# A change to a kernel

A Trainium2 kernel in raw Bass. Each change is traced through the code before it is run; then its result is given, and at the end why.

## The inputs

From the reference program:

~~~python
kernel_name = 'mk_macaron_d1_jaxref_r4_f9b17d'
~~~

The reference program's inputs, by name, type and shape:

~~~text
L0_attn_x: float32 [4, 512, 512]
L0_attn_Wq: float32 [2048, 512]
L0_attn_Wk: float32 [2048, 512]
L0_attn_Wv: float32 [2048, 512]
L0_attn_Wa: float32 [2048, 512]
L0_attn_ba: float32 [2048]
L0_attn_Wb: float32 [16, 512]
L0_attn_bb: float32 [16]
L0_attn_qconv_w: float32 [2048, 4]
L0_attn_qconv_b: float32 [2048]
L0_attn_kconv_w: float32 [2048, 4]
L0_attn_kconv_b: float32 [2048]
L0_attn_vconv_w: float32 [2048, 4]
L0_attn_vconv_b: float32 [2048]
L0_attn_Wg: float32 [2048, 512]
L0_attn_Wo: float32 [512, 2048]
L0_attn_ln_w: float32 [128]
L0_attn_ln_b: float32 [128]
L0_ffn_lut: float32 [16]
L0_ffn_gate_idx: int32 [1376, 512]
L0_ffn_up_idx: int32 [1376, 512]
L0_ffn_down_idx: int32 [512, 1376]
~~~

## The kernel

This version passes the check below. Parts that the changes do not touch are left out, as marked.

~~~python
from contextlib import ExitStack
import concourse.bass as bass
from concourse import mybir
F32 = mybir.dt.float32
BF16 = mybir.dt.bfloat16
I32 = mybir.dt.int32
ALU = mybir.AluOpType
ACT = mybir.ActivationFunctionType
AX = mybir.AxisListType
P = 128
B, T, HID = 4, 512, 512
TOK = B * T
H, D, K = 16, 128, 4
C = H * D
N = B * H
INTER, LUT = 1376, 16
KH = HID // P
# ... lines 18 to 23 left out
S2 = 1.0 / D
CH = 16
SUP = 64
CPS = SUP // CH
NCH = T // CH
DH = 64
NP = N * D // DH
SBLK = 512
NSB = N * D // SBLK
NPB = SBLK // D
def mid(ap, axis, n):
    a = ap.unsqueeze(axis)
    shape = list(a.shape)
    shape[axis] = n
    return a.broadcast_to(shape)
class Steps:
    def __init__(self, sem, per, turn):
        self.sem, self.per, self.turn, self.n = sem, per, turn, 0
    def mark(self, ins):
        ins.then_inc(self.sem, 1)
        self.n += 1
        return self.n
# ... lines 46 to 49 left out
class Space:
    def __init__(self, nc, ctx, tag):
        self.nc, self.ctx, self.tag = nc, ctx, tag
    def sb(self, name, shape, dt=F32):
        return self.ctx.enter_context(self.nc.sbuf_tensor(f"{self.tag}_{name}", shape, dt))
    def ps(self, name, n=1, shape=(P, 512), dt=F32):
        t = [self.ctx.enter_context(self.nc.psum_tensor(f"{self.tag}_{name}{j}", list(shape), dt)) for j in range(n)]
        return t if n > 1 else t[0]
    def sem(self, name):
        return self.ctx.enter_context(self.nc.semaphore(f"{self.tag}_{name}"))
    def sems(self, name, n):
        return [self.sem(f"{name}{j}") for j in range(n)]
# ... lines 62 to 66 left out
def dequantise(nc, wg, wu, wd, lut, gate_idx, up_idx, down_idx, wg_d, wu_d, wd_d):
    with ExitStack() as ctx:
        sp_ = Space(nc, ctx, "dq")
        idx = [sp_.sb(f"idx{j}", [P, KH * INTER + P], I32) for j in range(2)]
        lut_sb = sp_.sb("lut", [P, LUT])
# ... lines 72 to 74 left out
        idx_in = sp_.sems("idx_in", 3)
# ... lines 76 to 81 left out
        pieces = [(m, idx[m % 2][:, j * INTER:(j + 1) * INTER], w[:, j, :])
                  for m, w in ((0, wg), (1, wu)) for j in range(KH)]
        wdf = wd[:, :, :].rearrange("p a h -> p (a h)")
# ... lines 85 to 88 left out
        def _(sp):
            sp.dma_start(lut_sb[:, :], lut.rearrange("(o k) -> o k", o=1).broadcast_to([P, LUT])).then_inc(lut_in, 16)
            sp.dma_start(idx[0][:, 0:KH * INTER].rearrange("p (k o) -> p k o", k=KH),
                         gate_idx.rearrange("(k p) o -> p k o", p=P)).then_inc(idx_in[0], 16)
            sp.dma_start(idx[1][:, 0:KH * INTER].rearrange("p (k o) -> p k o", k=KH),
                         up_idx.rearrange("(k p) o -> p k o", p=P)).then_inc(idx_in[1], 16)
            sp.wait_ge(cast_done, 4)
            sp.dma_start(idx[0][:, 0:(OT - 1) * HID].rearrange("p (a h) -> p a h", h=HID),
                         down_idx[0:(OT - 1) * P, :].rearrange("(a p) h -> p a h", p=P)).then_inc(idx_in[2], 16)
            sp.dma_start(idx[0][0:OLAST, (OT - 1) * HID:nd], down_idx[(OT - 1) * P:INTER, :]).then_inc(idx_in[2], 16)
            for m, (w, d) in enumerate(((wg, wg_d), (wu, wu_d), (wd, wd_d))):
# ... lines 100 to 117 left out
        def _(dve):
            dve.wait_ge(lut_in, 16)
            for n, (m, src, dst) in enumerate(pieces):
                w = src.shape[1]
                dve.wait_ge(cast_done, n + 1)
                for k in range(LUT):
# ... lines 124 to 126 left out
                    if k == 0:
                        dve.tensor_scalar(dst, hot[0][:, 0:w], lut_sb[:, 0:1], None, ALU.mult).then_inc(acc_done, 1)
                    else:
                        dve.wait_ge(acc_done, LUT * n + k)
                        dve.scalar_tensor_tensor(dst, hot[k % 2][:, 0:w], lut_sb[:, k:k + 1], dst,
                                                 ALU.mult, ALU.add).then_inc(acc_done, 1)
def ffn(nc, tag, wg, wu, wd, src, dst, load=None):
    with ExitStack() as ctx:
        s_ = Space(nc, ctx, tag)
# ... lines 136 to 141 left out
        st = s_.sb("st", [P, TT, 6])
# ... lines 143 to 150 left out
        pu = s_.ps("pu", 2)
        po = s_.ps("po", 2)
        w_in = s_.sem("w_in")
        ident_done = s_.sem("ident_done")
        half_done = s_.sem("half_done")
        x_in = s_.sems("x_in", 2)
        y_out = s_.sems("y_out", 2)
# ... lines 158 to 173 left out
        def _(sp):
            if load:
                for w, d in load:
                    sp.dma_start(w[:, :, :], d).then_inc(w_in, 16)
# ... lines 178 to 195 left out
        def _(pe):
            pe.sem_inc(tp_free, BANKS)
            pe.sem_inc(h_done, BANKS)
            pe.wait_ge(ident_done, 2)
            if load:
                pe.wait_ge(w_in, 16 * len(load))
            with pe.Fori(0, NBLK // 2) as i:
                for u in range(2):
# ... lines 204 to 211 left out
                    for o in range(OT):
# ... lines 213 to 215 left out
                        for k in range(KH):
                            last = pe.matmul(pg[bank][0:m, :], wg[:, k, o * P:o * P + m], xnT[:, k, :],
                                             start=(k == 0), stop=(k == KH - 1))
                        last.then_inc(gate_done, 1)
                        for k in range(KH):
                            last = pe.matmul(pu[bank][0:m, :], wu[:, k, o * P:o * P + m], xnT[:, k, :],
# ... lines 222 to 224 left out
                    for t in range(TT):
# ... lines 226 to 229 left out
                        for o in range(OT):
                            m = P if o < OT - 1 else OLAST
                            last = pe.matmul(po[t % 2][:, :], hT[0:m, o, t * P:(t + 1) * P], wd[0:m, o, :],
# ... lines 233 to 249 left out
        def _(dve):
            with dve.Fori(0, NBLK // 2) as i:
                for u in range(2):
# ... lines 253 to 255 left out
                    for t in range(TT):
                        n = steps.mark(dve.bn_stats(st[:, t, :], x[u][:, t, :]))
                    steps.wait(dve, n)
                    dve.memset(hold[:, :], 0.0)
                    for t in range(TT):
                        m = steps.mark(dve.bn_aggr(mv[:, t, :], st[:, t, :]))
                    steps.wait(dve, m)
                    steps.mark(dve.tensor_scalar(ve[:, :], mv[:, :, 1], EPS, None, ALU.add))
# ... lines 264 to 266 left out
                    for t in range(TT):
                        dve.tensor_scalar(xn[:, t, :], x[u][:, t, :], mv[:, t, 0:1], rstd[:, t:t + 1],
                                          ALU.subtract, ALU.mult).then_inc(xn_done, 1)
                    for o in range(OT):
# ... lines 271 to 275 left out
                        dve.tensor_tensor(hT[0:m, o, :], sil[bank][0:m, :], pu[bank][0:m, :], ALU.mult).then_inc(h_done, 1)
                    for t in range(TT):
                        dve.wait_ge(o_done, blk * TT + t + 1)
                        dve.wait_ge(y_out[u], i * 16)
                        dve.scalar_tensor_tensor(y[u][:, t, :], po[t % 2][:, :], 0.5, x[u][:, t, :],
                                                 ALU.mult, ALU.add).then_inc(y_done, 1)
def decays(nc, x1, xnT_d, a_d, beta_d, Wa, ba, Wb, bb):
    with ExitStack() as ctx:
        s_ = Space(nc, ctx, "dc")
# ... lines 285 to 287 left out
        st = s_.sb("st", [P, TT, 6])
# ... lines 289 to 304 left out
        x_in = s_.sems("x_in", 2)
        w_in = s_.sem("w_in")
        wa_in = s_.sems("wa_in", 2)
# ... lines 308 to 320 left out
        a_out = s_.sems("a_out", RA)
# ... lines 322 to 327 left out
        def _(sp):
            sp.dma_start(x[0][:, :, :], xv[0]).then_inc(x_in[0], 16)
            sp.dma_start(x[1][:, :, :], xv[1]).then_inc(x_in[1], 16)
            sp.dma_start(wb[:, :, :], Wb.rearrange("(k p) c -> p k c", p=P)).then_inc(w_in, 16)
            sp.dma_start(bab[:, :], ba.rearrange("(o c) -> o c", o=1).broadcast_to([P, C])).then_inc(w_in, 16)
            sp.dma_start(bbc[:, :], bb.rearrange("(c o) -> c o", o=1)).then_inc(w_in, 16)
# ... lines 334 to 341 left out
            bv = beta_d.rearrange("(b q) c t -> q b c t", b=B)
            for b in range(B):
                sp.dma_start(bv[:, b, :, 0:T], be[:, b]).then_inc(beta_out, 16)
            for cb in range(CB):
# ... lines 346 to 349 left out
                with sp.Fori(0, NT // RA) as j:
                    for r in range(RA):
                        sp.wait_ge(sig_done, j * RA + (cb * NT + r + 1))
                        sp.dma_start(a_d[r * P:(r + 1) * P, j, cb * BLK:(cb + 1) * BLK], sa[r][:, :])\
# ... lines 354 to 367 left out
        def _(pe):
            pe.sem_inc(tp_free, 2)
            pe.sem_inc(sum_done, 4)
# ... lines 371 to 379 left out
            pe.wait_ge(w_in, 48)
# ... lines 381 to 398 left out
        def _(act):
# ... lines 400 to 403 left out
            act.wait_ge(w_in, 48)
# ... lines 405 to 415 left out
        def _(dve):
            for blk in range(NBLK):
                steps = Steps(stats, 2 * TT + 1, blk)
                dve.wait_ge(x_in[blk % 2], (blk // 2 + 1) * 16)
                for t in range(TT):
                    n = steps.mark(dve.bn_stats(st[:, t, :], x[blk % 2][:, t, :]))
                steps.wait(dve, n)
                for t in range(TT):
                    m = steps.mark(dve.bn_aggr(mv[:, t, :], st[:, t, :]))
                steps.wait(dve, m)
                steps.mark(dve.tensor_scalar(ve[:, :], mv[:, :, 1], EPS, None, ALU.add))
# ... lines 427 to 430 left out
                for t in range(TT):
                    dve.tensor_scalar(xn[:, t, :], x[blk % 2][:, t, :], mv[:, t, 0:1], rstd[:, t:t + 1],
                                      ALU.subtract, ALU.mult).then_inc(xn_done, 1)
            dve.wait_ge(w_in, 48)
            for cb in range(CB):
                with dve.Fori(0, NT // RA) as j:
                    for r in range(RA):
                        dve.wait_ge(pa_done, j * RA + (cb * NT + r + 1))
                        dve.wait_ge(a_out[r], (j + cb * (NT // RA)) * 16)
                        dve.tensor_tensor(sa[r][:, :], pa[r][:, :], bab[:, cb * BLK:(cb + 1) * BLK], ALU.add)\
                           .then_inc(sum_done, 1)
def heads(nc, xnT_d, kq_d, kt_d, v_d, Wqkv, conv):
    with ExitStack() as ctx:
        s_ = Space(nc, ctx, "hd")
# ... lines 445 to 449 left out
        R = 4
# ... lines 451 to 458 left out
        w_in = s_.sems("w_in", 2)
# ... lines 460 to 468 left out
        kq_out = [s_.sems(f"kq_out{u}", B) for u in range(2)]
        t_out = s_.sems("t_out", R)
# ... lines 471 to 481 left out
        def _(sp):
            for b in range(B):
                sp.dma_start(xnT[:, :, b * T:(b + 1) * T], xnT_d[:, :, b * T:(b + 1) * T]).then_inc(x_in, 16)
            with sp.Fori(0, H // 2) as i:
                for n in range(NU + LAG_EV):
                    if n < NU and UNITS[n][1] == 2:
                        u, m, b = UNITS[n]
                        sp.wait_ge(silu_done, i * NU + n + 1)
                        sp.dma_start(kq_d[:, b * H + i * 2 + u, 0:T, :], kq[u][b][:, :, :]).then_inc(kq_out[u][b], 16)
                    if n - LAG_EV in nth:
# ... lines 492 to 494 left out
                        dst = (kt_d, v_d)[m][0:T, b, :].rearrange("(t p) c -> p t c", p=P)
                        sp.dma_start(dst[:, :, bass.ds((i * 2 + u) * D, D)], tr[j % R][:, :, :]).then_inc(t_out[j % R], 16)
            for b in range(B):
                for u in range(2):
                    sp.wait_ge(kq_out[u][b], 16 * (H // 2))
            for r in range(R):
                sp.wait_ge(t_out[r], 16 * (H // 2) * NTR // R)
        @block.gpsimd
        def _(pool):
            identity_step(pool, ident, ident_done)
            pool.dma_start(cw[:, :, :, :], conv.rearrange("h p m k -> p h m k")).then_inc(cw_in, 16)
            with pool.Fori(0, H // 2) as i:
                for u in range(2):
                    pool.wait_ge(proj_done, i * NU)
                    pool.dma_start(w[u][:, :, :, :], Wqkv[i * 2 + u]).then_inc(w_in[u], 16)
        @block.tensor
        def _(pe):
            pe.sem_inc(conv_done, R)
            pe.sem_inc(tr_free, 2)
            pe.wait_ge(ident_done, 2)
            pe.wait_ge(x_in, 16 * B)
            with pe.Fori(0, H // 2) as i:
                for n in range(NU):
                    u, m, b = UNITS[n]
                    if m == 0 and b == 0:
                        pe.wait_ge(w_in[u], (i + 1) * 16)
                    pe.wait_ge(conv_done, i * NU + n + 1)
                    for k in range(KH):
                        last = pe.matmul(pp[n % R][:, :], w[u][:, m, k, :], xnT[:, k, b * T:(b + 1) * T],
                                         start=(k == 0), stop=(k == KH - 1))
                    last.then_inc(proj_done, 1)
                    if n - LAG_TR in nth:
                        j = nth[n - LAG_TR]
                        pe.wait_ge(silu_done, i * NU + n - LAG_TR + 1)
                        pe.wait_ge(tr_free, i * NTR + j + 1)
                        for t in range(TT):
                            last = pe.transpose(pt[j % 2][:, t * P:(t + 1) * P],
                                                result(n - LAG_TR)[:, t * P:(t + 1) * P], ident[:, :])
                        last.then_inc(tr_done, 1)
        @block.scalar
        def _(act):
            act.wait_ge(cw_in, 16)
            def silu(i, n):
                u, m, b = UNITS[n]
                act.wait_ge(conv_done, i * NU + n + 1 + R)
                if m != 1:
                    act.wait_ge(kq_out[u][b], i * 16)
                else:
                    act.wait_ge(tr_done, i * NTR + (nth[n - 3 * B] + 1 if u else 0))
                act.activation(result(n), yr[n % R][:, :], ACT.Silu).then_inc(silu_done, 1)
            with act.Fori(0, H // 2) as i:
                for n in range(NU):
                    u, m, b = UNITS[n]
                    if m == 0 and b == 0:
                        act.wait_ge(conv_done, i * NU + R)
                        act.activation(cwh[u][:, :, :], cw[:, bass.ds(i * 2 + u, 1), :, :].rearrange("p o m k -> p (o m) k"),
                                       ACT.Copy).then_inc(cwh_done, 1)
                        act.wait_ge(cwh_done, i * 2 + u + 1)
                    act.wait_ge(proj_done, i * NU + n + 1)
                    act.activation(yr[n % R][:, :], pp[n % R][:, :], ACT.Identity,
                                   bias=cwh[u][:, m, K:K + 1], scale=cwh[u][:, m, K - 1:K]).then_inc(conv_open, 1)
                    if n >= 1:
                        silu(i, n - 1)
                    if n - LAG_EV in nth:
                        j = nth[n - LAG_EV]
                        act.wait_ge(tr_done, i * NTR + j + 1)
                        act.wait_ge(t_out[j % R], 16 * (i * (NTR // R) + j // R))
                        act.activation(tr[j % R][:, :, :].rearrange("p t c -> p (t c)"), pt[j % 2][:, :], ACT.Copy)\
                           .then_inc(tr_free, 1)
                silu(i, NU - 1)
        @block.vector
        def _(dve):
            with dve.Fori(0, H // 2) as i:
                for n in range(NU):
                    u, m, b = UNITS[n]
                    dve.wait_ge(conv_open, i * NU + n + 1)
                    y, p = yr[n % R], pp[n % R]
                    for j in range(1, K):
                        ins = dve.scalar_tensor_tensor(y[:, j:T], p[:, 0:T - j], cwh[u][:, m, K - 1 - j:K - j],
                                                       y[:, j:T], ALU.mult, ALU.add)
                        if j < K - 1:
                            ins.then_inc(taps, 1)
# ... lines 577 to 583 stand in the diff
        kq = [s_.sb(f"kq{j}", [P, N, SUP, 2]) for j in range(2)]
        HALF = N // 2
        kt = s_.sb("kt", [P, HALF, D])
        wt = s_.sb("wt", [P, HALF, D])
        za = s_.sb("za", [P, HALF, D])
        A3 = za[96:99, :, :].rearrange("p n d -> p (n d)").bitcast(BF16)
        gs = [s_.sb(f"gs{j}", [P, SBLK]) for j in range(2)]
        av = [s_.sb(f"a{j}", [P, CH, DH]) for j in range(2)]
# ... lines 592 to 598 stand in the diff
        Ac = s_.sb("Ac", [P, CH + 1, DH])
        nbA = s_.sb("nbA", [P, CH, DH])
        r1 = s_.sb("r1", [P, DH])
        a3p = s_.sb("a3p", [P, 3, DH], BF16)
        ones3 = s_.sb("ones3", [3 + 96, P], BF16)
        pA = s_.ps("pA", 2)
        pU = s_.ps("pU", 2)
        pz = s_.ps("pz", 2)
        pG = s_.ps("pG", 2)
        start = s_.sem("start")
        pad_done = s_.sem("pad_done")
        kq_in = s_.sems("kq_in", 2)
        kt_in = s_.sems("kt_in", 2)
        a_in = s_.sems("a_in", 2)
        g2_in = s_.sems("g2_in", 2)
        g_done = s_.sem("g_done")
        gs_done = s_.sem("gs_done")
# ... lines 616 to 622 stand in the diff
        o_out = s_.sem("o_out")
        step = s_.sem("step")
        w_in = s_.sems("w_in", 2)
        A_in = s_.sem("A_in")
        A_done = s_.sem("A_done")
        U_done = s_.sem("U_done")
        S_dec = s_.sem("S_dec")
        S_done = s_.sem("S_done")
        LOOP = 8
        TURNS = NCH // LOOP
        GB = N * SUP // SBLK
        GN = SBLK // SUP
        PREP = CH + 7
        STEP = 2 + 2 * (CH - 1) + 2 * CH
        gdv = g_d
        av_d = a_d.rearrange("t b (q d) -> (b q) t d", d=DH)
        vv_d = v_d.rearrange("t b (q d) -> (b q) t d", d=DH)
# ... lines 640 to 647 stand in the diff
            sp.dma_start(bt[u][:, :, :], beta_d[:, :, bass.ds(t0, CH)]).then_inc(a_in[u], 16)
        def load_kt(sp, u, t0):
            for hf in range(2):
                r = 32 * (2 * u + hf)
                sp.dma_start(kt[r:r + CH, :, :], ktv[bass.ds(t0, CH), hf * HALF:(hf + 1) * HALF, :]).then_inc(kt_in[u], 16)
        def load_g(sp, u, par, j):
            for half in range(2):
                for q in range(2):
                    src = gdv[par, j * CH:(j + 1) * CH, q, :, j * CH:(j + 1) * CH].rearrange("t n s -> n t s")
                    dst = g2[u][half:P:2, q:q + CH, 1 - q, :]
                    sp.dma_start(dst, src).then_inc(g2_in[u], 16)
        @block.sync
        def _(sp):
            sp.dma_start(kq[0][:, :, :, :], kq_d[:, :, 0:SUP, :]).then_inc(kq_in[0], 16)
            load_chunk(sp, 0, 0)
            load_kt(sp, 0, 0)
            sp.dma_start(kq_d[:, :, T:T + SUP, :], kq_d[:, :, 0:SUP, :]).then_inc(pad_done, 16)
            for d in (a_d, v_d, kt_d):
                sp.dma_start(d[T:T + CH], d[0:CH]).then_inc(pad_done, 16)
            sp.dma_start(beta_d[:, :, T:T + CH], beta_d[:, :, 0:CH]).then_inc(pad_done, 16)
            sp.wait_ge(pad_done, 80)
            for m in range(GB):
                sp.wait_ge(gs_done, m + 1)
                sp.dma_start(gdv[0, :, :, m * GN:(m + 1) * GN, :].rearrange("t q n s -> (t q) n s"),
                             gs[m % 2][:, :].rearrange("p (n s) -> p n s", s=SUP)).then_inc(gs_out[m % 2], 16)
            for m in range(2):
                sp.wait_ge(gs_out[m], 16 * GB // 2)
            load_g(sp, 0, 0, 0)
            with sp.Fori(0, TURNS) as i:
                for cc in range(LOOP):
                    c = i * LOOP + cc
                    u, nu, j = cc % 2, (cc + 1) % 2, cc % CPS
                    banks_before = i * (LOOP * NSB) + cc * NSB
                    t_next = i * (LOOP * CH) + (cc + 1) * CH
                    if j == 0:
                        par = (cc // CPS + 1) % 2
                        nxt = (i * 2 + cc // CPS + 1) * SUP
                        sp.wait_ge(z_done, banks_before)
                        sp.dma_start(kq[par][:, :, :, :], kq_d[:, :, bass.ds(nxt, SUP), :]).then_inc(kq_in[par], 16)
                    sp.wait_ge(step, c * STEP)
                    sp.wait_ge(S_done, banks_before)
                    load_chunk(sp, nu, t_next)
                    load_kt(sp, nu, t_next)
                    if j < CPS - 1:
                        load_g(sp, nu, cc // CPS, j + 1)
                    sp.wait_ge(prep, c * PREP + PREP)
                    for r in range(3):
                        sp.dma_start(A3[r:r + 1, :].rearrange("o (p d) -> o p d", d=DH), a3p[:, r, :]).then_inc(A_in, 16)
                    if j == 2:
                        par = (cc // CPS + 1) % 2
                        sup = i * 2 + cc // CPS + 1
                        for m in range(GB):
                            sp.wait_ge(gs_done, sup * GB + m + 1)
                            sp.dma_start(gdv[par, :, :, m * GN:(m + 1) * GN, :].rearrange("t q n s -> (t q) n s"),
                                         gs[m % 2][:, :].rearrange("p (n s) -> p n s", s=SUP)).then_inc(gs_out[m % 2], 16)
                    if j == 3:
                        for m in range(2):
# ... lines 705 to 714 stand in the diff
                for m in range(GB):
                    act.wait_ge(g_done, sup * GB + m + 1)
                    act.wait_ge(gs_out[m % 2], sup * (16 * GB // 2) + 16 * (m // 2))
                    act.activation(gs[m % 2][:, :], pG[m % 2][:, :], ACT.Copy).then_inc(gs_done, 1)
            g_banks(0)
            with act.Fori(0, TURNS) as i:
                for cc in range(LOOP):
                    c = i * LOOP + cc
                    if cc % CPS == 2:
                        g_banks(i * 2 + cc // CPS + 1)
# ... lines 725 to 742 stand in the diff
                for m in range(GB):
                    if m >= 2:
                        pe.wait_ge(gs_done, sup * GB + m - 1)
                    else:
                        pe.wait_ge(gs_done, sup * GB)
                    for n in range(GN):
                        x = kq[par][:, m * GN + n, :, :]
                        last = pe.matmul(pG[m % 2][:, n * SUP:(n + 1) * SUP], x.rearrange("p t a -> p (t a)"), x[:, :, 0],
                                         start=True, stop=True)
                    last.then_inc(g_done, 1)
            pe.wait_ge(kq_in[0], 16)
            g_banks(0, 0)
            pe.sem_inc(z_done, NSB)
            pe.wait_ge(start, 5)
            with pe.Fori(0, TURNS) as i:
                for cc in range(LOOP):
                    c = i * LOOP + cc
                    u = cc % 2
                    if cc % CPS == 2:
                        par = (cc // CPS + 1) % 2
                        pe.wait_ge(kq_in[par], (i + 1) * 16 + (16 if par == 0 else 0))
                        g_banks(i * 2 + cc // CPS + 1, par)
                    j1 = (cc + 1) % CPS
# ... lines 766 to 772 stand in the diff
                            pe.wait_ge(S_done, c * NSB + m - 1)
                        pe.matmul(pA[m % 2][:, :], ones3[96:99, :], A3[:, m * SBLK:(m + 1) * SBLK],
                                  start=True, stop=True).then_inc(A_done, 1)
                        for n in range(NPB):
                            nn = (m % (NSB // 2)) * NPB + n
                            r = 32 * (2 * u + hf)
                            last = pe.matmul(pU[m % 2][:, n * D:(n + 1) * D], kt[r:r + CH, nn, :], wt[r:r + CH, nn, :],
                                             start=True, stop=True)
                        last.then_inc(U_done, 1)
                    def project(m):
                        pe.wait_ge(S_done, c * NSB + m + 1)
                        if m >= 2:
                            pe.wait_ge(zs_done, (c + 1) * NSB + m - 1)
                        else:
                            pe.wait_ge(zs_done, (c + 1) * NSB)
                        for n in range(NPB):
                            nn = m * NPB + n
                            last = pe.matmul(pz[m % 2][0:32, n * D:(n + 1) * D],
                                             kq[par1][:, nn, j1 * CH:(j1 + 1) * CH, :].rearrange("p t a -> p (t a)"), S[:, nn, :],
                                             start=True, stop=True)
                        last.then_inc(z_done, 1)
                    for m in range(NSB + 2):
                        if m < NSB:
                            decay_update(m)
                        if m >= 2:
                            project(m - 2)
        @block.gpsimd
        def _(pool):
            pool.memset(ones3[96:99, :], 1.0).then_inc(start, 1)
            pool.wait_ge(start, 1)
            pool.memset(S[:, :, :], 0.0).then_inc(start, 1)
            pool.memset(z[:, :, :, :], 0.0).then_inc(start, 1)
# ... lines 805 to 811 stand in the diff
                one = Ac[:, 0, :]
                pool.wait_ge(a_in[u], uses * 48)
                st.mark(pool.tensor_tensor(vv[u][:, :, :], vv[u][:, :, :], mid(bt[u][:, 0, :], 2, DH), ALU.mult))
                for t in range(CH):
                    if t:
                        st.wait(pool, n)
                    n = st.mark(pool.tensor_tensor(Ac[:, t + 1, :], Ac[:, t, :], av[u][:, t, :], ALU.mult))
                st.wait(pool, n)
                st.mark(pool.tensor_tensor(nbA[:, :, :], Ac[:, 0:CH, :], mid(bt[u][:, 1, :], 2, DH), ALU.mult))
                n = st.mark(pool.tensor_tensor(a3p[:, 0, :], Ac[:, CH, :], one, ALU.mult))
                st.wait(pool, n)
                n = st.mark(pool.tensor_tensor(r1[:, :], Ac[:, CH, :], a3p[:, 0, :], ALU.subtract))
                st.wait(pool, n)
                n = st.mark(pool.tensor_tensor(a3p[:, 1, :], r1[:, :], one, ALU.mult))
                st.wait(pool, n)
                n = st.mark(pool.tensor_tensor(r1[:, :], r1[:, :], a3p[:, 1, :], ALU.subtract))
                st.wait(pool, n)
                st.mark(pool.tensor_tensor(a3p[:, 2, :], r1[:, :], one, ALU.mult))
                st.end()
            prepare(0, 0, 1)
            with pool.Fori(0, TURNS) as i:
# ... lines 833 to 852 stand in the diff
            pool.wait_ge(gs_out[1], 16 * (GB // 2) * (T // SUP + 1))
        @block.vector
        def _(dve):
            dve.wait_ge(start, 5)
            with dve.Fori(0, TURNS) as i:
                for cc in range(LOOP):
# ... lines 859 to 870 stand in the diff
                    red = None
                    for t in range(CH):
                        if t:
                            st.mark(dve.tensor_tensor(w[:, 0:t, :], w[:, 0:t, :], mid(av[u][:, t, :], 1, t), ALU.mult))
                            st.wait(dve, red)
                            n = st.mark(dve.scalar_tensor_tensor(w[:, t, :], o[:, CH, :], bt[u][:, 1, t:t + 1], w[:, t, :],
                                                                 ALU.mult, ALU.add))
                        st.wait(dve, n)
                        last = t == CH - 1
                        q = 1 if last else 2
                        n = st.mark(dve.tensor_tensor(
                            prod[:, 0:q, 0:t + 1, :], mid(w[:, 0:t + 1, :], 1, q),
                            mid(g2[u][:, t + 1, 0:q, 0:t + 1], 3, DH), ALU.mult))
                        st.wait(dve, n)
                        dst = o[:, t:t + 1, :] if last else o[:, t:CH + 1:CH - t, :]
                        red = st.mark(dve.tensor_reduce(dst, prod[:, 0:q, 0:t + 1, :].rearrange("p q s d -> p q d s"),
                                                        AX.X, ALU.add))
                    st.end()
                    for m in range(NSB):
                        blk = S[:, m * NPB:(m + 1) * NPB, :].rearrange("p n d -> p (n d)")
                        dve.wait_ge(A_done, c * NSB + m + 1)
                        dve.tensor_tensor(blk, blk, pA[m % 2][:, :], ALU.mult).then_inc(S_dec, 1)
                        dve.wait_ge(S_dec, c * NSB + m + 1)
                        dve.wait_ge(U_done, c * NSB + m + 1)
                        dve.tensor_tensor(blk, blk, pU[m % 2][:, :], ALU.add).then_inc(S_done, 1)
def attn_out(nc, x1, xnT_d, o_d, x2, Wg, Wo, ln_w, ln_b):
    with ExitStack() as ctx:
        s_ = Space(nc, ctx, "ao")
        wg = s_.sb("wg", [P, KH, C])
        wo = s_.sb("wo", [P, H, HID])
        lnw = s_.sb("lnw", [P, 1])
        lnb = s_.sb("lnb", [P, 1])
        o = [s_.sb(f"o{j}", [P, TT, C]) for j in range(2)]
        oT = s_.sb("oT", [P, H, T])
        xnT = s_.sb("xnT", [P, KH, T])
        x = s_.sb("x", [P, TT, HID])
        st = s_.sb("st", [P, H, 6])
        mv = s_.sb("mv", [P, H, 2])
        ve = s_.sb("ve", [P, H])
        half = s_.sb("half", [P, H])
        rstd = s_.sb("rstd", [P, H])
        hold = s_.sb("hold", [P, 1])
        ident = s_.sb("ident", [P, P])
        gg = [s_.sb(f"g{j}", [P, T]) for j in range(2)]
        pg = s_.ps("pg", 2)
        pt = s_.ps("pt", 2)
        po = s_.ps("po", 2)
        ident_done = s_.sem("ident_done")
        half_done = s_.sem("half_done")
        w_in = s_.sem("w_in")
        o_in = s_.sems("o_in", 2)
        xT_in = s_.sem("xT_in")
        x_in = s_.sem("x_in")
        stats = s_.sem("stats")
        rstd_done = s_.sem("rstd_done")
        on_done = s_.sem("on_done")
        g_done = s_.sem("g_done")
        t_done = s_.sem("t_done")
        sig_done = s_.sem("sig_done")
        aff_done = s_.sem("aff_done")
        gated = s_.sem("gated")
        p_done = s_.sem("p_done")
        y_done = s_.sem("y_done")
        y_out = s_.sem("y_out")
        ov = o_d.rearrange("(t p) b c -> b p t c", p=P)
        xv = x1.rearrange("(b t p) h -> b p t h", t=TT, p=P)
        yv = x2.rearrange("(b t p) h -> b p t h", t=TT, p=P)
        STATS = 2 * H + 1
        block = ctx.enter_context(nc.Block())
        @block.sync
        def _(sp):
            sp.dma_start(lnw[:, :], ln_w.rearrange("(c o) -> c o", o=1)).then_inc(w_in, 16)
            sp.dma_start(lnb[:, :], ln_b.rearrange("(c o) -> c o", o=1)).then_inc(w_in, 16)
            sp.dma_start(wg[:, :, :], Wg.rearrange("(k p) c -> p k c", p=P)).then_inc(w_in, 16)
            sp.dma_start(wo[:, :, :], Wo.rearrange("(k p) c -> p k c", p=P)).then_inc(w_in, 16)
            with sp.Fori(0, B // 2) as i:
                for u in range(2):
                    b = i * 2 + u
                    sp.wait_ge(t_done, i * (2 * H))
                    sp.dma_start(o[u][:, :, :], ov[b]).then_inc(o_in[u], 16)
# ... lines 951 to 958 left out
            pool.wait_ge(half_done, 1)
            with pool.Fori(0, B) as b:
                for t in range(TT):
                    pool.wait_ge(stats, (b * TT + t + 1) * STATS)
                    pool.tensor_tensor(rstd[:, :], ve[:, :], half[:, :], ALU.pow).then_inc(rstd_done, 1)
                pool.wait_ge(y_done, b * TT + TT)
                pool.dma_start(yv[b], x[:, :, :]).then_inc(y_out, 16)
            pool.wait_ge(y_out, 16 * B)
        @block.tensor
        def _(pe):
            pe.sem_inc(gated, 2)
            pe.wait_ge(ident_done, 2)
            pe.wait_ge(w_in, 64)
            with pe.Fori(0, B // 2) as i:
                for u in range(2):
                    b = i * 2 + u
                    pe.wait_ge(xT_in, b * 16 + 16)
                    pe.wait_ge(on_done, (b * TT + TT) * H)
                    for h in range(H):
                        pe.wait_ge(gated, b * H + h + 1)
                        for k in range(KH):
                            last = pe.matmul(pg[h % 2][:, :], wg[:, k, h * D:(h + 1) * D], xnT[:, k, :],
                                             start=(k == 0), stop=(k == KH - 1))
                        last.then_inc(g_done, 1)
                        for t in range(TT):
                            last = pe.transpose(pt[h % 2][:, t * P:(t + 1) * P], o[u][:, t, h * D:(h + 1) * D], ident[:, :])
                        last.then_inc(t_done, 1)
                    pe.wait_ge(gated, b * H + H + 2)
                    for t in range(TT):
                        if t >= 2:
                            pe.wait_ge(y_done, b * TT + t - 1)
                        else:
                            pe.wait_ge(y_done, b * TT)
                        for h in range(H):
                            last = pe.matmul(po[t % 2][:, :], oT[:, h, t * P:(t + 1) * P], wo[:, h, :],
                                             start=(h == 0), stop=(h == H - 1))
                        last.then_inc(p_done, 1)
        @block.scalar
        def _(act):
            act.wait_ge(w_in, 64)
            with act.Fori(0, B) as b:
                for h in range(H):
                    act.wait_ge(g_done, b * H + h + 1)
                    act.wait_ge(gated, b * H + h + 1)
                    act.activation(gg[h % 2][:, :], pg[h % 2][:, :], ACT.Sigmoid).then_inc(sig_done, 1)
                    act.wait_ge(t_done, b * H + h + 1)
                    act.wait_ge(p_done, b * TT)
                    act.activation(oT[:, h, :], pt[h % 2][:, :], ACT.Identity, bias=lnb[:, 0:1], scale=lnw[:, 0:1])\
                       .then_inc(aff_done, 1)
        @block.vector
        def _(dve):
            with dve.Fori(0, B // 2) as i:
                for u in range(2):
                    b = i * 2 + u
                    dve.wait_ge(o_in[u], i * 16 + 16)
                    for t in range(TT):
                        s = Steps(stats, STATS, b * TT + t)
                        for h in range(H):
                            n = s.mark(dve.bn_stats(st[:, h, :], o[u][:, t, h * D:(h + 1) * D]))
                        s.wait(dve, n)
                        dve.memset(hold[:, :], 0.0)
                        for h in range(H):
                            n = s.mark(dve.bn_aggr(mv[:, h, :], st[:, h, :]))
                        s.wait(dve, n)
                        s.mark(dve.tensor_scalar(ve[:, :], mv[:, :, 1], EPS / S2, None, ALU.add))
                        s.end()
                        dve.wait_ge(rstd_done, b * TT + t + 1)
                        for h in range(H):
                            blk = o[u][:, t, h * D:(h + 1) * D]
                            dve.tensor_scalar(blk, blk, mv[:, h, 0:1], rstd[:, h:h + 1], ALU.subtract, ALU.mult)\
                               .then_inc(on_done, 1)
                    for h in range(H):
                        dve.wait_ge(sig_done, b * H + h + 1)
                        dve.wait_ge(aff_done, b * H + h + 1)
                        dve.tensor_tensor(oT[:, h, :], oT[:, h, :], gg[h % 2][:, :], ALU.mult).then_inc(gated, 1)
                    dve.wait_ge(x_in, b * 16 + 16)
                    for t in range(TT):
                        dve.wait_ge(p_done, b * TT + t + 1)
                        dve.tensor_tensor(x[:, t, :], x[:, t, :], po[t % 2][:, :], ALU.add).then_inc(y_done, 1)
def program(nc, t):
# ... lines 1039 to 1064 stand in the diff
    import numpy as np
    import concourse.bacc as bacc
    from concourse.bass_utils import run_bass_kernel_spmd
    g = {k.split("_", 2)[2]: np.asarray(v) for k, v in inputs.items()}
    per_head = lambda W: W.reshape(H, D, KH, P).transpose(0, 3, 2, 1)
    arrays = {
        "x": g["x"].reshape(TOK, HID),
        "lut": g["lut"],
        "gate_idx": g["gate_idx"].T, "up_idx": g["up_idx"].T, "down_idx": g["down_idx"].T,
        "Wa": g["Wa"].T, "ba": g["ba"],
        "Wb": np.repeat(g["Wb"], 2, axis=0).T, "bb": np.repeat(g["bb"], 2),
        "Wqkv": np.stack([per_head(g[n]) for n in ("Wk", "Wv", "Wq")], axis=2),
        "conv": np.stack([np.concatenate([g[n + "conv_w"], g[n + "conv_b"][:, None]], axis=1).reshape(H, D, K + 1)
                          for n in "kvq"], axis=2),
        "Wg": g["Wg"].T, "Wo": g["Wo"].T, "ln_w": g["ln_w"], "ln_b": g["ln_b"],
    }
    arrays = {f"in_{k}": np.ascontiguousarray(v) for k, v in arrays.items()}
    nc = bacc.Bacc("TRN2", target_bir_lowering=False, num_devices=1)
    t = {k[3:]: nc.dram_tensor(k, v.shape, mybir.dt.from_np(v.dtype), kind="ExternalInput").ap() for k, v in arrays.items()}
    t["out"] = nc.dram_tensor("out", (TOK, HID), F32, kind="ExternalOutput").ap()
    program(nc, t)
    r = run_bass_kernel_spmd(nc, [arrays], core_ids=[0])
    return r.results[0]["out"].reshape(B, T, HID)
~~~

## The check

Each version is built for the chip and then run in the instruction-level simulator with its race detector on. The run must end, and the outputs must be finite and agree with the reference within bounds. A version can fail by a data race, a semaphore race, a deadlock, NaN or inf, wrong values, a read of memory that it has not written, or a refusal by the build. The simulator fills memory that was never written with NaN and refuses most reads of bytes that still belong to an earlier tile.

## Change 1, to the kernel above

~~~diff
--- before.py
+++ after.py
@@ -577,7 +577,7 @@
                             dve.wait_ge(taps, i * (2 * NU) + 2 * n + j)
                         else:
                             ins.then_inc(conv_done, 1)
-def scan(nc, kq_d, kt_d, v_d, a_d, beta_d, g_d, o_d):
+def scan(nc, kq_d, kt_d, v_d, a_d, beta_d, g_d, z_d, w_d, o_d):
     with ExitStack() as ctx:
         s_ = Space(nc, ctx, "sc")
         S = s_.sb("S", [P, N, D])
@@ -592,7 +592,7 @@
         vv = [s_.sb(f"v{j}", [P, CH, DH]) for j in range(2)]
         bt = [s_.sb(f"bt{j}", [P, 2, CH]) for j in range(2)]
         g2 = [s_.sb(f"g2{j}", [P, CH + 1, 2, CH]) for j in range(2)]
-        z = s_.sb("z", [P, 2, CH, DH])
+        z = s_.sb("z", [P, CH, 2, DH])
         w = s_.sb("w", [P, CH, DH])
         prod = s_.sb("prod", [P, 2, CH, DH])
         o = s_.sb("o", [P, CH + 1, DH])
@@ -616,7 +616,9 @@
         gs_out = s_.sems("gs_out", 2)
         z_done = s_.sem("z_done")
         zs_done = s_.sem("zs_done")
+        z_out = s_.sems("z_out", 2)
         z_in = s_.sem("z_in")
+        w_out = s_.sem("w_out")
         prep = s_.sem("prep")
         zq_done = s_.sem("zq_done")
         o_sum = s_.sem("o_sum")
@@ -640,8 +642,6 @@
         ov_d = o_d.rearrange("t b (q d) -> (b q) t d", d=DH)
         ktv = kt_d.rearrange("t b (h d) -> t (b h) d", d=D)
         block = ctx.enter_context(nc.Block())
-        def rows(t, r, lo, n):
-            return t[r:r + 1, :, :].rearrange("o n d -> o (n d)")[:, lo:lo + n * DH].rearrange("o (p d) -> o p d", d=DH)
         def load_chunk(sp, u, t0):
             sp.dma_start(av[u][:, :, :], av_d[:, bass.ds(t0, CH), :]).then_inc(a_in[u], 16)
             sp.dma_start(vv[u][:, :, :], vv_d[:, bass.ds(t0, CH), :]).then_inc(a_in[u], 16)
@@ -705,10 +705,17 @@
                             sp.wait_ge(gs_out[m], (i * 2 + cc // CPS + 2) * (16 * GB // 2))
                         load_g(sp, nu, (cc // CPS + 1) % 2, 0)
                     sp.wait_ge(step, c * STEP + STEP)
-                    for s in range(CH):
-                        for hf in range(2):
-                            r = 32 * (2 * u + hf) + s
-                            sp.dma_start(rows(wt, r, 0, P // 2), w[hf * 64:(hf + 1) * 64, s, :]).then_inc(w_in[u], 16)
+                    sp.dma_start(w_d[u].rearrange("s (p d) -> p s d", d=DH), w[:, :, :]).then_inc(w_out, 16)
+                    sp.wait_ge(w_out, c * 16 + 16)
+                    for hf in range(2):
+                        r = 32 * (2 * u + hf)
+                        sp.dma_start(wt[r:r + CH, :, :].rearrange("s n d -> s (n d)"),
+                                     w_d[u, :, hf * (HALF * D):(hf + 1) * (HALF * D)]).then_inc(w_in[u], 16)
+                    sp.wait_ge(zq_done, c + 1)
+                    for hf in range(2):
+                        sp.wait_ge(z_out[hf], c * 16 + 16)
+                        sp.dma_start(z[hf * 64:(hf + 1) * 64, :, :, :].rearrange("p t q d -> p (t q) d"),
+                                     z_d[hf].rearrange("r (p d) -> p r d", d=DH)).then_inc(z_in, 16)
         @block.scalar
         def _(act):
             def g_banks(sup):
@@ -725,18 +732,15 @@
                     for m in range(NSB):
                         hf = m // (NSB // 2)
                         act.wait_ge(z_done, (c + 1) * NSB + m + 1)
-                        if m == 0:
-                            act.wait_ge(z_in, (c + 1) * (64 * 16))
+                        if m % (NSB // 2) == 0:
+                            act.wait_ge(z_in, c * 32 + 32)
                         mm = m % (NSB // 2)
                         act.activation(za[32 * hf:32 * hf + 32, mm * NPB:(mm + 1) * NPB, :].rearrange("p n d -> p (n d)"),
                                        pz[m % 2][0:32, :], ACT.Copy).then_inc(zs_done, 1)
-                    for hf in range(2):
-                        act.wait_ge(zs_done, (c + 1) * NSB + (hf + 1) * (NSB // 2))
-                        if hf == 0:
-                            act.wait_ge(o_sum, c + 1)
-                        for r in range(2 * CH):
-                            act.dma_start(z[hf * 64:(hf + 1) * 64, r % 2, r // 2, :], rows(za, 32 * hf + r, 0, P // 2))\
-                               .then_inc(z_in, 16)
+                        if m % (NSB // 2) == NSB // 2 - 1:
+                            act.wait_ge(zs_done, (c + 1) * NSB + m + 1)
+                            act.dma_start(z_d[hf], za[32 * hf:32 * hf + 32, :, :].rearrange("r n d -> r (n d)"))\
+                               .then_inc(z_out[hf], 16)
         @block.tensor
         def _(pe):
             def g_banks(sup, par):
@@ -766,7 +770,7 @@
                     par1 = ((cc + 1) // CPS) % 2
                     pe.wait_ge(A_in, (c + 1) * 48)
                     pe.wait_ge(kt_in[u], (i * 4 + cc // 2 + 1) * 32)
-                    pe.wait_ge(w_in[u], (i * 4 + cc // 2 + 1) * (16 * 2 * CH))
+                    pe.wait_ge(w_in[u], (i * 4 + cc // 2 + 1) * 32)
                     def decay_update(m):
                         hf = m // (NSB // 2)
                         if m >= 2:
@@ -805,7 +809,7 @@
             pool.memset(Ac[:, 0, :], 1.0).then_inc(start, 1)
             pool.wait_ge(start, 4)
             pool.sem_inc(zs_done, NSB)
-            pool.sem_inc(z_in, 64 * 16)
+            pool.sem_inc(z_in, 32)
             pool.sem_inc(start, 1)
             def prepare(turn, u, uses):
                 st = Steps(prep, PREP, turn)
@@ -833,20 +837,20 @@
                 for cc in range(LOOP):
                     c = i * LOOP + cc
                     nu = (cc + 1) % 2
-                    pool.wait_ge(z_in, (c + 1) * (64 * 16))
-                    pool.tensor_tensor(z[:, 1, :, :], z[:, 1, :, :], Ac[:, 1:CH + 1, :], ALU.mult).then_inc(zq_done, 1)
+                    pool.wait_ge(z_in, c * 32 + 32)
+                    pool.tensor_tensor(z[:, :, 1, :], z[:, :, 1, :], Ac[:, 1:CH + 1, :], ALU.mult).then_inc(zq_done, 1)
                     pool.wait_ge(step, c * STEP + 1)
                     pool.wait_ge(A_in, (c + 1) * 48)
                     pool.wait_ge(zq_done, c + 1)
                     prepare(c + 1, nu, i * 4 + (cc + 1) // 2 + 1)
                     pool.wait_ge(step, c * STEP + STEP)
-                    pool.tensor_tensor(o[:, 0:CH, :], o[:, 0:CH, :], z[:, 1, :, :], ALU.add).then_inc(o_sum, 1)
+                    pool.tensor_tensor(o[:, 0:CH, :], o[:, 0:CH, :], z[:, :, 1, :], ALU.add).then_inc(o_sum, 1)
                     pool.wait_ge(o_sum, c + 1)
                     pool.dma_start(ov_d[:, bass.ds(c * CH, CH), :], o[:, 0:CH, :]).then_inc(o_out, 16)
             pool.wait_ge(o_out, 16 * NCH)
             for u in range(2):
                 pool.wait_ge(kq_in[u], 16 * (TURNS + (u == 0)))
-            pool.wait_ge(z_in, (NCH + 1) * (64 * 16))
+            pool.wait_ge(z_in, 32 * (NCH + 1))
             pool.wait_ge(g2_in[0], 64 * (NCH // 2 + 1))
             pool.wait_ge(kt_in[0], 32 * (NCH // 2 + 1))
             pool.wait_ge(gs_out[0], 16 * (GB // 2) * (T // SUP + 1))
@@ -859,12 +863,12 @@
                     c = i * LOOP + cc
                     u = cc % 2
                     st = Steps(step, STEP, c)
-                    dve.wait_ge(z_in, (c + 1) * (64 * 16))
+                    dve.wait_ge(z_in, c * 32 + 32)
                     dve.wait_ge(prep, c * PREP + PREP)
-                    n = st.mark(dve.tensor_tensor(prod[:, 0, :, :], z[:, 0, :, :], nbA[:, :, :], ALU.mult))
+                    n = st.mark(dve.tensor_tensor(prod[:, 0, :, :], z[:, :, 0, :], nbA[:, :, :], ALU.mult))
                     st.wait(dve, n)
                     pu = (cc + 1) % 2
-                    dve.wait_ge(w_in[pu], (i * 4 + (cc + 1) // 2) * (16 * 2 * CH))
+                    dve.wait_ge(w_in[pu], (i * 4 + (cc + 1) // 2) * 32)
                     n = st.mark(dve.tensor_tensor(w[:, :, :], prod[:, 0, :, :], vv[u][:, :, :], ALU.add))
                     dve.wait_ge(g2_in[u], (i * 4 + cc // 2 + 1) * 64)
                     dve.wait_ge(o_out, c * 16)
@@ -1039,26 +1043,28 @@
     ffn_w = [("wg", [P, KH, INTER]), ("wu", [P, KH, INTER]), ("wd", [P, OT, HID])]
     def scratch(name, shape, dt=F32):
         return nc.dram_tensor(name, tuple(shape), dt, kind="Internal").ap()
-    w_d = [scratch(n + "_d", s) for n, s in ffn_w]
+    ffn_d = [scratch(n + "_d", s) for n, s in ffn_w]
     x1, x2 = scratch("x1_d", [TOK, HID]), scratch("x2_d", [TOK, HID])
     xnT_d = scratch("xnT_d", [P, KH, TOK])
     a_d, v_d, kt_d = (scratch(n, [T + CH, B, C]) for n in ("a_d", "v_d", "kt_d"))
     o_d = scratch("o_d", [T, B, C])
     beta_d = scratch("beta_d", [NP, 2, T + CH])
     kq_d = scratch("kq_d", [P, N, T + SUP, 2])
+    z_d = scratch("z_d", [2, 2 * CH, N * D // 2])
+    w_d = scratch("w_d", [2, CH, N * D])
     g_d = scratch("g_d", [2, SUP, 2, N, SUP])
     def with_weights(tag, body):
         with ExitStack() as ctx:
             body(*[ctx.enter_context(nc.sbuf_tensor(f"{tag}_{n}", s, F32)) for n, s in ffn_w])
     def first(wg, wu, wd):
-        dequantise(nc, wg, wu, wd, t["lut"], t["gate_idx"], t["up_idx"], t["down_idx"], *w_d)
+        dequantise(nc, wg, wu, wd, t["lut"], t["gate_idx"], t["up_idx"], t["down_idx"], *ffn_d)
         ffn(nc, "f1", wg, wu, wd, t["x"], x1)
     def second(wg, wu, wd):
-        ffn(nc, "f2", wg, wu, wd, x2, t["out"], load=list(zip((wg, wu, wd), w_d)))
+        ffn(nc, "f2", wg, wu, wd, x2, t["out"], load=list(zip((wg, wu, wd), ffn_d)))
     with_weights("m1", first)
     decays(nc, x1, xnT_d, a_d, beta_d, t["Wa"], t["ba"], t["Wb"], t["bb"])
     heads(nc, xnT_d, kq_d, kt_d, v_d, t["Wqkv"], t["conv"])
-    scan(nc, kq_d, kt_d, v_d, a_d, beta_d, g_d, o_d)
+    scan(nc, kq_d, kt_d, v_d, a_d, beta_d, g_d, z_d, w_d, o_d)
     attn_out(nc, x1, xnT_d, o_d, x2, t["Wg"], t["Wo"], t["ln_w"], t["ln_b"])
     with_weights("m2", second)
 def kernel(**inputs):
~~~

### Trace

1. The hunks in order.
 - `scan` gains the DRAM arguments `z_d` and `w_d`.
 - `z` goes from [P, 2, CH, DH] to [P, CH, 2, DH], with the same byte count.
 - New semaphores: `z_out` (two) and `w_out`.
 - `rows` is deleted.
 - Sync: 32 row DMAs of `w` into `wt` become one DMA `w` -> `w_d[u]` and two DMAs `w_d[u]` -> `wt`. Two DMAs `z_d[hf]` -> `z` are added, after waits on `zq_done` and `z_out`.
 - Scalar: 64 row DMAs of `za` into `z` become two DMAs `za` -> `z_d[hf]`. The wait on `o_sum` is deleted.
 - PE: the `w_in` unit becomes 32.
 - Pool and vector: `z_in` and `w_in` constants change, and indices become `z[:, :, q, :]`.
 - `program`: the old `w_d` list becomes `ffn_d`; scratch `z_d` [2, 32, 4096] and `w_d` [2, 16, 8192] are added.

2. Shapes. N = 64, D = 128, so N*D = 8192 = 128 * 64. `w_d[u].rearrange("s (p d) -> p s d", d=DH)` is [128, 16, 64], which equals `w`. Each reload reads [16, 4096] into `wt[r:r + CH]`, whose row is HALF*D = 32*128 = 4096. `z_d[hf]` viewed as `p r d` is [64, 32, 64]; the `z` side is [64, 16*2, 64]. Row r lands at t = r//2, q = r%2, the same mapping as the deleted `z[.., r % 2, r // 2, :]`. Partitions come from dim 0 alone on every SBUF side: `w`, `z`, `wt` and `za`. Descriptor counts are small: 128*16 = 2048 runs for `w`. Shapes close.

3. `w` path. Could the reload read `w_d` before it is written? `sp.wait_ge(w_out, c * 16 + 16)` stands between them; c = 0 needs 16, c = 1 needs 32, c = 31 needs 512, with one increment of 16 per chunk. The Trainium skill's DMA page says that only the full completion count orders a dependent DMA, and this wait is that count. Could chunk c+2 overwrite `w_d[u]` while chunk c's reload reads it? At chunk c+1 the sync engine waits `S_done` >= (c+1)*16. That needs `U_done`, and PE issued those matmuls only after `w_in[u]` reached (i*4 + cc//2 + 1)*32, both reload DMAs. Closed.

4. `w` rewritten by vector. At cc = 0, i = 0: `w_in[1]` >= 0, no earlier chunk. At cc = 1: `w_in[0]` >= 32, which is chunk 0's two reloads, issued after `w_out` 16. At cc = 0, i = 1: `w_in[1]` >= 128 = 4 uses * 32. So the DMA out of `w` is finished before the write. `wt` reuse at c+2 is behind the same `S_done` wait. Closed.

5. `z_in` counts. The pool's `sem_inc(z_in, 32)` gives 32 and each chunk adds 2*16. At c = 0 waits ask 32; c = 1 asks 64; c = 31 asks 1024; the tail asks 32*33 = 1056 = 32 + 32*32. For c = 1, 64 can come only from the initial 32 plus both DMAs of chunk 0, because chunk 1's DMAs need `z_out[hf]` of chunk 1, and scalar starts that chunk's first half after `z_in` >= 64. The second scalar wait at m = 8 asks for the value already passed at m = 0. No ambiguity.

6. `z_d` and `za` reuse. Scalar writes `za` and then `z_d[hf]` of chunk c+1 only after `z_in` >= (c+1)*32 + 32, so both `z_d` reads of chunk c are complete, and those followed `z_out`, so the `za` reads are complete too. `zs_done` before the scalar DMA: the seed is 16, and after m = 7 of chunk 0 it is 24 = 1*16 + 7 + 1. After m = 15 it is 32. The DMA therefore reads finished activations. `A3` sits on partitions 96 to 98 and the halves on 0 to 63; they are disjoint. Closed.

7. Deadlock. Sync at chunk c now stays until `zq_done` c+1 and `z_out` (c+1)*16. Pool reaches the c-th multiply once `z_in` is c*32 + 32, which chunk c-1 supplied. Scalar needs `z_done`, from PE, from `A_in`, `kt_in` and `w_in`, all issued earlier by sync in this or an earlier chunk. `prepare(c+1)` needs `a_in[nu]`, loaded by sync earlier in chunk c. At cc = 2 the G banks are served by sync before its `step` wait. Nothing waits on a later sync DMA, so no cycle appears.

8. Overwriting `z`. Who reads `z` in chunk c, and does each reader finish before the sync DMA that loads the next values?
 - Vector reads `z[:, :, 0, :]` in its first marked op; `sp.wait_ge(step, c * STEP + STEP)` covers it.
 - Pool multiplies `z[:, :, 1, :]` in place; `sp.wait_ge(zq_done, c + 1)` covers it.
 - Pool reads again: `pool.tensor_tensor(o[:, 0:CH, :], o[:, 0:CH, :], z[:, :, 1, :], ALU.add).then_inc(o_sum, 1)`, issued after `pool.wait_ge(step, c * STEP + STEP)`. In chunk c its completion is signalled only by `o_sum`, then by `o_out` through the following DMA.

9. Does the sync engine inherit `o_sum` c+1 by another route? Take c = 0. After `step` = STEP, pool may start the add and sync may start the `w` DMA; both depend on the same event. Sync then waits `w_out` (its own DMA), `zq_done` 1 (a pool op before the add) and `z_out[0]` 16. `z_out[0]` comes from scalar, which waits `z_done`, `z_in` 32 and `zs_done`. `z_done` comes from PE, which waits `S_done`, `zs_done`, `A_in` 48, `kt_in`, `w_in`, `A_done`/`U_done` consumers on vector. Vector's state update waits `A_done`, `S_dec`, `U_done`. None of these follows pool's add. Vector's `o_out` wait in chunk 0 asks for 0; the one that covers this add asks for 16 and belongs to chunk 1. `prep` and `A_in` of chunk 0 also precede the add.

10. Middle and last trips. At c = 13, sync waits `zq_done` 14, while `o_sum` 14 has no waiter except pool itself. Vector's `o_out` wait at c = 13 asks 208, covering adds 0 to 12 only. At c = 31 the same holds, and the DMA is still issued. In the old code `act.wait_ge(o_sum, c + 1)` under `if hf == 0` was exactly this edge, and the diff removes it without putting it in sync.

11. Do the bytes overlap? The DMA for hf = 0 writes `z[0:64, :, :, :]`, both q planes; hf = 1 writes partitions 64 to 127. Pool's add reads q = 1 on all 128 partitions. The overlap is full. In time, the DMA chain and 16 state blocks probably take longer than the add, so values might come out right, but no semaphore orders the read before the write.

12. Names. `first` and `second` use `ffn_d`, so the FFN weights are not confused with the new `w_d`. `z_d` and `w_d` are both written before any read. The `z` memset still precedes `start` 5. Operand shapes of `z[:, :, 0, :]` are [P, 16, 64], matching `nbA`.

13. Weighing. The `w`, `wt`, `za` and `z_d` handoffs and all counts close. The unordered pair is the sync DMA into `z` against pool's `o_sum` add, present in every chunk from the first and independent of values. The forecast is a data race on `z`.

Verdict before the run: it fails with a data race (chance of passing: 7 in 100).

### Result

The version failed with a data race.

~~~text
RaceCondition: Single-core race (core 0)
WRITE(sc_z) without proper synchronization with prior op READ(sc_z) which is Pool instruction #97, but this WRITE is only synchronized with Pool instructions through #73. The current op is SDMA packets on HWDGE queue of SP (qSPDynamicHW) engines 0,1,2,3,4,5,6,7,8,9,10,11,12,13,14,15 (#327 on engine 0).
Prior Instruction I-7551 :  PL TensorTensor wait:S[sc_step]>=R[Pool_tmp_7548] out=[dt.float32@sc_o_set:[[1088, 128], [1, 1024]]] in=[dt.float32@sc_o_set:[[1088, 128], [1, 1024]], dt.float32@sc_z_set+64:[[2048, 128], [128, 16], [1, 64]]] op=AluOpType.add  update:S[sc_o_sum]++1
Current Instruction I-3996 :  SP DMACopy wait:S[sc_z_out0]>=R[SP_tmp_3987] out=[dt.float32@sc_z_set:[[2048, 64], [64, 32], [1, 64]]] in=[dt.float32@z_d_set:[[64, 64], [4096, 32], [1, 64]]] queue=qSPDynamicHW mode=Copy oob_is_err=True cce_op=AluOpType.bypass single_packet=False ant_dge_precooked=False  update:S[sc_z_in]+=16
~~~

## Trying a fix

Steps 8 to 10 found this. Pool #97 is the `o_sum` add reading `z[:, :, 1, :]`; #73, the last Pool op ordered, precedes it. `z_out0` carries no edge from the add. Sync needs `o_sum` at c + 1 before both `z` loads.

~~~diff
--- before.py
+++ after.py
@@ -713,4 +713,5 @@
                                      w_d[u, :, hf * (HALF * D):(hf + 1) * (HALF * D)]).then_inc(w_in[u], 16)
                     sp.wait_ge(zq_done, c + 1)
+                    sp.wait_ge(o_sum, c + 1)
                     for hf in range(2):
                         sp.wait_ge(z_out[hf], c * 16 + 16)
~~~

The add of chunk c brings `o_sum` to c + 1, so both loads now follow the last read of `z`. Pool reaches that add with `a_in` and `A_in` loads that sync issued earlier in the chunk, and `step`, which sync already awaits, so no cycle appears. Later `o_sum` increments follow the counted ones. The remaining risk is a second race in the `z_d` or `w_d` handoffs, hidden until now; their recount closes. Chance of passing: 90 in 100.

The patched version passed the check.

The run confirms that the added `o_sum` wait closes the race with no deadlock in the simulator; the patched version was not run on a chip. This cures the fault. The loads into `z` can no longer start before `prepare` and the add have finished, as was already so before change 1. The kept `zq_done` wait is now implied, since Pool passes it before the add. The `o_sum` wait could also stand on scalar before its first-half DMA into `z_d`, since sync awaits `z_out[0]` before both loads.

## Why change 1 failed

A refill must be ordered after the completion of every read of the old bytes. `step` only permits the add to start, and `zq_done` signals an earlier Pool op. Before the change, `act.wait_ge(o_sum, c + 1)` guarded the write of `z`.

The Trainium skill's architecture page calls unsynchronised access to the same memory a real hazard. A chip has no ordering here either, so it could add the next chunk's values into `o`.

The trace in hindsight. The forecast before the first run was right, and by the reported cause. Steps 8 to 10 decided it.

Step 11 is false in "the DMA chain and 16 state blocks" as far as the hf = 0 load goes. Of scalar's two DMAs into `z_d`, that load awaits only the one that raises `z_out[0]`, which follows m = 7. PE issues `project(7)` after `decay_update(9)`, which waits `S_done` for c*16 + 8, so 8 state blocks suffice. Step 11's claim that values might come out right is a guess that no run settles.

The pass of the patched version settles that the new counts and the longer sync sequence neither deadlock nor race in the simulator.

To carry over. When a refill of a buffer moves to another queue, list every reader of the old contents, and check that the refill is ordered, by its own wait or through another engine's, after the completion of every one of them. A wait for an earlier in-place op on the same buffer does not cover a later read.
